# A change to a kernel

A Trainium2 kernel in Tile for eight cores. Each change is traced through the code before it is run; then its result is given, and at the end why.

## The inputs

From the reference program:

~~~python
kernel_name = 'mk_recurrent_d1_jaxref_r8_e57d2d'
~~~

The reference program's inputs, by name, type and shape, before any split over the cores:

~~~text
L0_attn_x: bfloat16 [1, 1024, 256]
L0_attn_Wq: bfloat16 [256, 256]
L0_attn_Wk: bfloat16 [256, 256]
L0_attn_Wv: bfloat16 [256, 256]
L0_attn_Wo: bfloat16 [256, 256]
L0_attn_lambda_q1: bfloat16 [16]
L0_attn_lambda_k1: bfloat16 [16]
L0_attn_lambda_q2: bfloat16 [16]
L0_attn_lambda_k2: bfloat16 [16]
L0_attn_g: bfloat16 [32]
L0_ffn_gate_w: bfloat16 [16, 256]
L0_ffn_expert_bias: bfloat16 [16]
L0_ffn_w1: bfloat16 [16, 256, 176]
L0_ffn_w2: bfloat16 [16, 176, 256]
L0_ffn_w3: bfloat16 [16, 256, 176]
L0_ffn_sw1: bfloat16 [256, 352]
L0_ffn_sw2: bfloat16 [352, 256]
L0_ffn_sw3: bfloat16 [256, 352]
~~~

## The kernel

This version passes the check below. Lines that stand in the diff are not repeated here, as marked.

~~~python
import math
import concourse.bass as bass
from concourse import mybir
F32 = mybir.dt.float32
BF = mybir.dt.bfloat16
# ... lines 6 to 344 stand in the diff
~~~

## The check

Each version is built for the chip and then run in the instruction-level simulator with its race detector on. The run must end, and the outputs must be finite and agree with the reference within bounds. A version can fail by a data race, a semaphore race, a deadlock, NaN or inf, wrong values, a read of memory that it has not written, or a refusal by the build. The simulator fills memory that was never written with NaN and refuses most reads of bytes that still belong to an earlier tile. Tile gives a tile its slot at its first write; tiles of one tag take their slots in the order in which the code first writes them, while other ready work may be reordered; a deadlock over slots is found when the kernel is built. The race detector takes semaphore waits and drains, with what follows from them, as order. Queue order serves between TensorE's matmuls and transposes, except in the row-tile case below; on another engine it does not order a compute instruction's write after an earlier compute instruction's read, whatever the distance. It also counts as data races, when nothing orders them, two engines on one PSUM bank and 32-partition quadrant, reads included; two matmuls from different row tiles of one tiling mode into one bank and quadrant; and two Pool instructions in which different Q7 cores both read or both write the same 16 partitions, the cores being counted from each operand's start partition. A wait on an engine's compute instruction covers its earlier compute instructions. Most reads of SBUF or PSUM bytes last written under another tensor's name are refused, padding included.

## Change 1, to the kernel above

~~~diff
--- before.py
+++ after.py
@@ -6,339 +6,357 @@
 ALU = mybir.AluOpType
 ACTF = mybir.ActivationFunctionType
 AX = mybir.AxisListType
+ET = mybir.EngineType
 LAMBDA_INIT = 0.8 - 0.6 * math.exp(-0.3 * 12)
 EPS = 1e-5
 NEG = -1.0e30
 GROUPS = [list(range(8))]
 def input_shard_spec():
-    cores = ("core_a", "core_b", "hbm")
-    return {
-        "L0_attn_Wq": (None, cores),
-        "L0_attn_Wk": (None, cores),
-        "L0_attn_Wv": (None, cores),
-    }
-def bc(ap, pos, n):
-    v = ap.unsqueeze(pos)
-    shape = list(v.shape)
-    shape[pos] = n
-    return v.to_broadcast(shape)
+    return {"L0_attn_x": (None, ("core_a", "core_b", "hbm"), None)}
 def kernel(tc, ins, outs):
     nc = tc.nc
+    out = outs[0]
     ins = {k: v[tuple(slice(None) for _ in v.shape)] for k, v in ins.items()}
     x = ins["L0_attn_x"]
-    out = outs[0]
     V, A, T, G, S = nc.vector, nc.scalar, nc.tensor, nc.gpsimd, nc.sync
     with (
         tc.sbuf_pool(name="sb", bufs=1) as sb,
         tc.psum_pool(name="ps", bufs=1) as ps,
+        tc.manual_schedule(engines={ET.PE, ET.Activation, ET.DVE, ET.Pool, ET.SP}),
     ):
-        def big():
-            return ps.tile([128, 1024], F32, tag="big", bufs=2, name="big")
-        def sm(dt=F32, n=512):
-            return ps.tile([128, n], dt, tag="sm", bufs=2, name="sm")
-        xt = sb.tile([128, 8, 256], BF, name="xt")
-        xo = sb.tile([128, 256], BF, name="xo")
-        pid = S.partition_id()
-        xr = x[0].rearrange("(b p) d -> p b d", p=128)
-        S.dma_start(out=xt[:, 0:4, :], in_=xr[:, 0:4, :])
-        A.dma_start(out=xt[:, 4:8, :], in_=xr[:, 4:8, :])
-        S.dma_start(out=xo[:], in_=x[0][bass.ds(pid * 128, 128), :])
-        wq = sb.tile([128, 2, 32], BF, name="wq")
-        wk = sb.tile([128, 2, 32], BF, name="wk")
-        wv = sb.tile([128, 2, 32], BF, name="wv")
-        for t, n in ((wk, "L0_attn_Wk"), (wq, "L0_attn_Wq"), (wv, "L0_attn_Wv")):
-            G.dma_start(out=t[:], in_=ins[n].rearrange("(p k) c -> p k c", k=2))
-        gw = sb.tile([16, 256], BF, name="gw")
-        G.dma_start(out=gw[:], in_=ins["L0_ffn_gate_w"])
-        w1 = sb.tile([128, 16, 2, 176], BF, name="w1")
-        w3 = sb.tile([128, 16, 2, 176], BF, name="w3")
-        sw1 = sb.tile([128, 2, 352], BF, name="sw1")
-        sw3 = sb.tile([128, 2, 352], BF, name="sw3")
-        w2 = sb.tile([128, 22, 256], BF, name="w2")
-        sw2 = sb.tile([128, 3, 256], BF, name="sw2")
-        wo = sb.tile([128, 2, 256], BF, name="wo")
-        for q in range(4):
-            e = slice(4 * q, 4 * q + 4)
-            S.dma_start(out=w1[:, e], in_=ins["L0_ffn_w1"][e].rearrange("e (p k) c -> p e k c", k=2))
-            S.dma_start(out=w3[:, e], in_=ins["L0_ffn_w3"][e].rearrange("e (p k) c -> p e k c", k=2))
-        S.dma_start(out=sw1[:], in_=ins["L0_ffn_sw1"].rearrange("(p k) c -> p k c", k=2))
-        S.dma_start(out=sw3[:], in_=ins["L0_ffn_sw3"].rearrange("(p k) c -> p k c", k=2))
+        def tile(shape, dt, name, **kw):
+            return sb.tile(shape, dt, name=name, **kw)
+        def sm(name, dt=F32, n=512):
+            return ps.tile([128, n], dt, tag="sm", bufs=3, name=name)
+        def after(inst, dep, why):
+            tc.add_manual_dep(inst.ins, dep.ins.name,
+                              mybir.DependencyInfo(mybir.DependencyClass.Sync, mybir.DependencyReason.DATA),
+                              reason=why)
+        xo = tile([128, 256], BF, "xo")
+        wq = tile([128, 2, 256], BF, "wq")
+        wk = tile([128, 2, 256], BF, "wk")
+        wv = tile([128, 2, 256], BF, "wv")
+        gw = tile([16, 256], BF, "gw")
+        biasb = tile([128, 16], BF, "biasb")
+        w1 = tile([128, 16, 2, 176], BF, "w1")
+        w3 = tile([128, 16, 2, 176], BF, "w3")
+        sw1 = tile([128, 2, 352], BF, "sw1")
+        sw3 = tile([128, 2, 352], BF, "sw3")
+        w2 = tile([128, 22, 256], BF, "w2")
+        sw2 = tile([128, 3, 256], BF, "sw2")
+        wo = tile([128, 2, 256], BF, "wo")
+        lamv = tile([128, 4, 16], BF, "lamv")
+        gv = tile([128, 1], BF, "gv")
+        ident = tile([128, 128], BF, "ident")
+        ones = tile([128, 128], BF, "ones")
+        epsc = tile([128, 1], F32, "epsc")
+        expo = tile([128, 8], F32, "expo")
+        warm = tile([128, 512], BF, "warm")
+        srcQ = tile([128, 4, 128], BF, "srcQ")
+        srcK = tile([128, 4, 128], BF, "srcK")
+        srcV = tile([128, 8, 33], BF, "srcV")
+        qa = tile([64, 8, 128], BF, "qa")
+        ka = tile([64, 8, 128], BF, "ka")
+        vA = tile([128, 8, 33], BF, "vA")
+        os_ = tile([128, 8, 32], BF, "os_")
+        orx = tile([128, 8, 32], BF, "orx")
+        hb = tile([128, 25 * 128], BF, "hb")
+        def pk(name, e=None):
+            s = ins[name] if e is None else ins[name][e]
+            if e is None:
+                return s.rearrange("(p k) c -> p k c", k=2)
+            return s.rearrange("e (p k) c -> p e k c", k=2)
+        A.dma_start(out=wk[:], in_=pk("L0_attn_Wk"))
+        S.dma_start(out=xo[:], in_=x[0])
+        S.dma_start(out=wq[:], in_=pk("L0_attn_Wq"))
+        A.dma_start(out=wv[:], in_=pk("L0_attn_Wv"))
+        S.dma_start(out=gw[:], in_=ins["L0_ffn_gate_w"])
+        S.dma_start(out=biasb[:], in_=ins["L0_ffn_expert_bias"].partition_broadcast(128))
+        def load_pair(g):
+            e = slice(2 * g, 2 * g + 2)
+            return (S.dma_start(out=w1[:, e], in_=pk("L0_ffn_w1", e)),
+                    S.dma_start(out=w3[:, e], in_=pk("L0_ffn_w3", e)))
+        for g in range(3):
+            load_pair(g)
+        V.memset(warm[:], 0.0)
+        V.memset(epsc[:], EPS)
+        V.memset(expo[:], -0.5)
+        V.memset(srcK[:], 1.0)
+        V.memset(srcV[:], 1.0)
+        V.memset(hb[:, 3168:3200], 0.0)
+        G.memset(ident[:], 0.0)
+        G.affine_select(out=ident[:], in_=ident[:], compare_op=ALU.not_equal, fill=1.0,
+                        base=0, pattern=[[-1, 128]], channel_multiplier=1)
+        G.memset(ones[:], 1.0)
+        pw = ps.tile([128, 1024], F32, tag="sp", bufs=2, name="pw")
+        for i in range(7):
+            T.matmul(pw[:, 0:512], lhsT=warm[:, 0:128], rhs=warm[:], start=True, stop=True)
+        with tc.collective(replica_groups=GROUPS, shared_outs=[qa[:], ka[:], vA[:]], sems=3) as cc:
+            st = tile([128, 6], F32, "st")
+            mv = tile([128, 2], F32, "mv")
+            rstd = tile([128, 1], F32, "rstd")
+            xn = tile([128, 256], BF, "xn")
+            xoT = tile([128, 2, 128], BF, "xoT")
+            xrT = tile([128, 2, 128], BF, "xrT")
+            gT = tile([128, 2, 16], BF, "gT")
+            prt = sm("prt", BF, 1024)
+            for k in range(2):
+                T.transpose(prt[:, 128 * k : 128 * k + 128], xo[:, k::2], ident[:])
+            V.bn_stats(out=st[:], in_=xo[:])
+            V.bn_aggr(out=mv[:], in_=st[:])
+            A.activation(rstd[:], mv[:, 1:2], ACTF.Sqrt, bias=epsc[:])
+            V.reciprocal(rstd[:], rstd[:])
+            V.tensor_scalar(out=xn[:], in0=xo[:], scalar1=mv[:, 0:1], scalar2=rstd[:],
+                            op0=ALU.subtract, op1=ALU.mult)
+            A.copy(xrT[:], prt[:, 0:256].rearrange("p (k t) -> p k t", k=2))
+            pt = sm("pt", BF, 1024)
+            for k in range(2):
+                T.transpose(pt[:, 128 * k : 128 * k + 128], xn[:, k::2], ident[:])
+            V.tensor_copy(xoT[:], pt[:, 0:256].rearrange("p (k t) -> p k t", k=2))
+            pqk = ps.tile([128, 1024], F32, tag="sp", bufs=2, name="pqk")
+            for i, w in ((2, wk), (3, wk), (0, wq), (1, wq)):
+                wr = w[:].rearrange("p k (h s d) -> p k h s d", h=8, s=2)
+                o0 = 512 * (i // 2) + 128 * (i % 2)
+                for k in range(2):
+                    T.matmul(pqk[:, o0 : o0 + 128], lhsT=wr[:, k, :, i % 2, :],
+                             rhs=xoT[:, k, :], start=(k == 0), stop=(k == 1))
+            pv = sm("pv")
+            for k in range(2):
+                T.matmul(pv[:, 0:256], lhsT=xoT[:, k, :], rhs=wv[:, k, :], start=(k == 0), stop=(k == 1))
+            qv = srcQ[:].rearrange("p (s z) t -> p z s t", z=2)
+            kv = srcK[:].rearrange("p (s z) t -> p z s t", z=2)
+            kcp = V.tensor_copy(kv[:, 0], pqk[:, 512:768].rearrange("p (s t) -> p s t", s=2))
+            A.copy(qv[:, 0], pqk[:, 0:256].rearrange("p (s t) -> p s t", s=2))
+            for s in range(2):
+                V.scalar_tensor_tensor(out=srcQ[:, 2 * s + 1, :], in0=srcK[:, 2 * s, :], scalar=-1.0,
+                                       in1=pqk[:, 128 * s : 128 * s + 128], op0=ALU.mult, op1=ALU.mult)
+            A.copy(srcV[:, :, 0:32], pv[:, 0:256].rearrange("p (h d) -> p h d", h=8))
+            pat = "R (S a) c t -> S (c a) R t"
+            ik = cc.remote_dma_broadcast_einops(ka[:], srcK[:], remote_sem=cc.sems[0], rearrange=pat)
+            iq = cc.remote_dma_broadcast_einops(qa[:], srcQ[:], remote_sem=cc.sems[1], rearrange=pat)
+            iv = cc.remote_dma_broadcast_einops(vA[:], srcV[:], remote_sem=cc.sems[2], rearrange="R p S f -> S p R f")
+            cc.wait_inc(cc.sems[0], ik, acquire=[ka[:]])
+            cc.wait_inc(cc.sems[1], iq, acquire=[qa[:]])
+            cc.wait_inc(cc.sems[2], iv, acquire=[vA[:]])
+        first = True
+        for g in range(3, 8):
+            d = load_pair(g)
+            if first:
+                after(d[0], kcp, "weights behind the exchange")
+                first = False
+        S.dma_start(out=sw1[:], in_=pk("L0_ffn_sw1"))
+        S.dma_start(out=sw3[:], in_=pk("L0_ffn_sw3"))
         w2f = ins["L0_ffn_w2"].rearrange("e h d -> (e h) d").rearrange("(k p) d -> p k d", p=128)
-        S.dma_start(out=w2[:, 0:11], in_=w2f[:, 0:11])
-        S.dma_start(out=w2[:, 11:22], in_=w2f[:, 11:22])
+        S.dma_start(out=w2[:, 0:8], in_=w2f[:, 0:8])
+        S.dma_start(out=w2[:, 8:16], in_=w2f[:, 8:16])
+        S.dma_start(out=w2[:, 16:22], in_=w2f[:, 16:22])
         S.dma_start(out=sw2[:, 0:2], in_=ins["L0_ffn_sw2"][0:256].rearrange("(k p) d -> p k d", p=128))
         S.dma_start(out=sw2[0:96, 2], in_=ins["L0_ffn_sw2"][256:352])
         S.dma_start(out=wo[:], in_=ins["L0_attn_Wo"].rearrange("(k p) c -> p k c", p=128))
-        lamv = sb.tile([128, 4, 16], BF, name="lamv")
         for i, n in enumerate(("q1", "k1", "q2", "k2")):
             G.dma_start(out=lamv[:, i, :], in_=ins["L0_attn_lambda_" + n].partition_broadcast(128))
-        gv = sb.tile([128, 1], BF, name="gv")
         for i in range(4):
             G.dma_start(out=gv[32 * i : 32 * i + 32, :], in_=ins["L0_attn_g"].unsqueeze(1))
-        biasb = sb.tile([128, 16], BF, name="biasb")
-        G.dma_start(out=biasb[:], in_=ins["L0_ffn_expert_bias"].partition_broadcast(128))
-        ident = sb.tile([128, 128], BF, name="ident")
-        G.memset(ident[:], 0.0)
-        G.affine_select(out=ident[:], in_=ident[:], compare_op=ALU.not_equal, fill=1.0,
-                        base=0, pattern=[[-1, 128]], channel_multiplier=1)
-        cmask = sb.tile([128, 128], BF, name="cmask")
-        G.memset(cmask[:], 0.0)
-        G.affine_select(out=cmask[:], in_=cmask[:], compare_op=ALU.is_ge, fill=NEG,
-                        base=0, pattern=[[-1, 128]], channel_multiplier=1)
-        ones = sb.tile([128, 128], BF, name="ones")
-        G.memset(ones[:], 1.0)
-        NM = sb.tile([128, 8 * 128 + 128], BF, name="NM")
-        G.memset(NM[:], 0.0)
-        kT = sb.tile([128, 1024], BF, name="kT")
-        qT = sb.tile([128, 1024], BF, name="qT")
-        wqp = sb.tile([128, 2, 128], BF, name="wqp")
-        wkp = sb.tile([128, 2, 128], BF, name="wkp")
-        V.memset(wqp[:], 0.0)
-        V.memset(wkp[:], 0.0)
-        vA = sb.tile([128, 8, 33], BF, name="vA")
-        G.memset(vA[:], 1.0)
-        epsc = sb.tile([128, 1], F32, name="epsc")
-        G.memset(epsc[:], EPS)
-        expo = sb.tile([128, 8], F32, name="expo")
-        G.memset(expo[:], -0.5)
-        for h in range(2):
-            V.tensor_copy(wqp[:, :, 64 * h : 64 * h + 16], wq[:, :, 16 * h : 16 * h + 16])
-            V.tensor_copy(wkp[:, :, 64 * h : 64 * h + 16], wk[:, :, 16 * h : 16 * h + 16])
-        st = sb.tile([128, 9, 6], F32, name="st")
-        mv = sb.tile([128, 9, 2], F32, name="mv")
-        rstd = sb.tile([128, 9, 1], F32, name="rstd")
-        nbias = sb.tile([128, 9, 1], F32, name="nbias")
-        xn = sb.tile([128, 9, 256], BF, name="xn")
-        for grp in ((0, 1, 2, 3), (4, 5, 6, 7), (8,)):
-            for b in grp:
-                src = xo[:] if b == 8 else xt[:, b, :]
-                V.bn_stats(out=st[:, b, :], in_=src)
-                V.bn_aggr(out=mv[:, b, :], in_=st[:, b, :])
-            sl = slice(grp[0], grp[-1] + 1)
-            A.activation(rstd[:, sl, :], mv[:, sl, 1:2], ACTF.Sqrt, bias=epsc[:])
-            V.reciprocal(rstd[:, sl, :], rstd[:, sl, :])
-            for b in grp:
-                src = xo[:] if b == 8 else xt[:, b, :]
-                V.tensor_scalar(out=xn[:, b, :], in0=src, scalar1=mv[:, b, 0:1], scalar2=rstd[:, b, :],
-                                op0=ALU.subtract, op1=ALU.mult)
-        xT = sb.tile([128, 2, 1024], BF, name="xT")
-        xoT = sb.tile([128, 2, 128], BF, name="xoT")
-        xrT = sb.tile([128, 2, 128], BF, name="xrT")
-        for half in range(2):
-            pt = ps.tile([128, 2, 4, 128], BF, tag="big", bufs=2, name="pt")
-            for j in range(4):
-                for k in range(2):
-                    T.transpose(pt[:, k, j, :], xn[:, 4 * half + j, k::2], ident[:])
-            for k in range(2):
-                V.tensor_copy(xT[:, k, 512 * half : 512 * half + 512], pt[:, k].rearrange("p a b -> p (a b)"))
-        pq = big()
-        pk = big()
-        for c in range(2):
-            cs = slice(512 * c, 512 * c + 512)
-            for k in range(2):
-                T.matmul(pk[:, cs], lhsT=wkp[:, k, :], rhs=xT[:, k, cs], start=(k == 0), stop=(k == 1))
-            for k in range(2):
-                T.matmul(pq[:, cs], lhsT=wqp[:, k, :], rhs=xT[:, k, cs], start=(k == 0), stop=(k == 1))
-            A.copy(kT[:, cs], pk[:, cs])
-            V.tensor_copy(qT[:, cs], pq[:, cs])
-        G.memset(kT[32:64, :], 1.0)
-        G.memset(kT[96:128, :], 1.0)
-        pv = sm()
-        for b in range(8):
-            for k in range(2):
-                T.matmul(pv[:, 32 * b : 32 * b + 32], lhsT=xT[:, k, 128 * b : 128 * b + 128],
-                         rhs=wv[:, k, :], start=(k == 0), stop=(k == 1))
-        V.tensor_copy(vA[:, :, 0:32], pv[:, 0:256].rearrange("p (b d) -> p b d", b=8))
-        for j in range(8):
-            n = 128 * (j + 1)
-            for h in range(2):
-                r = slice(64 * h, 64 * h + 32)
-                sp = big()
-                for c in range(0, n, 512):
-                    w = min(512, n - c)
-                    last = c + w == n
-                    T.matmul(sp[:, c : c + w], lhsT=qT[r, 128 * j : 128 * j + 128], rhs=kT[r, c : c + w],
-                             start=True, stop=not last, skip_group_check=True)
-                    if last:
-                        T.matmul(sp[:, n - 128 : n], lhsT=ident[:], rhs=cmask[:], start=False, stop=True, skip_group_check=True)
-                o = 129 * j + 32 + 64 * h
-                V.tensor_reduce(out=NM[:, o : o + 1], in_=sp[:, 0:n], axis=AX.X, op=ALU.max, negate=True)
-        pe = big()
-        for c in range(2):
-            cs = slice(512 * c, 512 * c + 512)
-            for k in range(2):
-                T.matmul(pe[:, cs], lhsT=wqp[:, k, :], rhs=xT[:, k, cs], start=(k == 0), stop=False, skip_group_check=True)
-            for j in range(4 * c, 4 * c + 4):
-                T.matmul(pe[:, 128 * j : 128 * j + 128], lhsT=NM[:, 128 * j : 128 * j + 128], rhs=ident[:],
-                         start=False, stop=(j % 4 == 3), skip_group_check=True)
-            qTa = sb.tile([128, 512], BF, name=f"qTa{c}")
-            if c == 0:
-                qa0 = qTa
-                A.copy(qTa[:], pe[:, cs])
-            else:
-                qa1 = qTa
-                V.tensor_copy(qTa[:], pe[:, cs])
-        O = [ps.tile([128, 8, 33], F32, name=f"O{h}") for h in range(2)]
-        for i in range(8):
-            for h in range(2):
-                r = slice(64 * h, 64 * h + 64)
-                n = 1024 - 128 * i
-                sp = big()
-                t = 128 * i
-                while t < 1024:
-                    w = min(512, 512 * (t // 512 + 1) - t)
-                    o = t - 128 * i
-                    w = min(w, 512 * (o // 512 + 1) - o)
-                    qa = (qa0, qa1)[t // 512]
-                    T.matmul(sp[:, o : o + w], lhsT=kT[r, 128 * i : 128 * i + 128], rhs=qa[r, t % 512 : t % 512 + w],
-                             start=True, stop=True, skip_group_check=True)
-                    t += w
-                P = sb.tile([128, 1024], BF, tag="P", bufs=4, name="P")
-                A.activation(P[:, 0:n], sp[:, 0:n], ACTF.Exp, scale=0.25)
-                G.affine_select(out=P[:, 0:128], in_=P[:, 0:128], compare_op=ALU.is_ge, fill=0.0,
-                                base=0, pattern=[[1, 128]], channel_multiplier=-1)
-                for j in range(i, 8):
-                    T.matmul(O[h][:, j, :], lhsT=P[:, 128 * (j - i) : 128 * (j - i) + 128], rhs=vA[:, i, :],
-                             start=(i == 0 and j == 0), stop=(i == 7), skip_group_check=True)
-        lm = sb.tile([128, 2, 16], F32, name="lm")
-        ls = sb.tile([128, 2, 1], F32, name="ls")
-        lam = sb.tile([128, 1], F32, name="lam")
-        lv = lamv[:].rearrange("p (a b) d -> p a b d", b=2)
-        V.tensor_mul(lm[:], lv[:, :, 0, :], lv[:, :, 1, :])
-        V.tensor_reduce(out=ls[:], in_=lm[:], axis=AX.X, op=ALU.add)
-        A.activation(ls[:], ls[:], ACTF.Exp)
-        V.tensor_scalar(out=lam[:], in0=ls[:, 1, :], scalar1=ls[:, 0, :], scalar2=-LAMBDA_INIT,
-                        op0=ALU.subtract, op1=ALU.add)
-        rl = sb.tile([128, 2, 8, 1], F32, name="rl")
-        on = sb.tile([128, 2, 8, 32], F32, name="on")
-        for h in range(2):
-            V.reciprocal(rl[:, h], O[h][:, :, 32:33])
-            if h == 1:
-                V.tensor_scalar(out=rl[:, 1], in0=rl[:, 1], scalar1=lam[:], scalar2=None, op0=ALU.mult)
-            V.tensor_tensor(out=on[:, h], in0=O[h][:, :, 0:32], in1=rl[:, h].to_broadcast([128, 8, 32]), op=ALU.mult)
-        od = sb.tile([128, 8, 32], F32, name="od")
-        osq = sb.tile([128, 8, 32], F32, name="osq")
-        ms = sb.tile([128, 8], F32, name="ms")
-        V.tensor_add(od[:], on[:, 0], on[:, 1])
-        V.tensor_mul(osq[:], od[:], od[:])
-        V.tensor_reduce(out=ms[:], in_=osq[:], axis=AX.X, op=ALU.add)
-        V.tensor_scalar(out=ms[:], in0=ms[:], scalar1=1.0 / 32, scalar2=EPS, op0=ALU.mult, op1=ALU.add)
-        rms = sb.tile([128, 8], F32, name="rms")
-        G.tensor_tensor(out=rms[:], in0=ms[:], in1=expo[:], op=ALU.pow)
-        os_ = sb.tile([128, 8, 32], BF, name="os_")
-        V.tensor_tensor(out=os_[:], in0=od[:], in1=rms[:].unsqueeze(2).to_broadcast([128, 8, 32]), op=ALU.mult)
-        orx = sb.tile([128, 8, 32], BF, name="orx")
-        with tc.collective(replica_groups=GROUPS, shared_outs=[orx[:]], sems=1) as cc:
-            (recv,) = cc.sems
-            inc = cc.remote_dma_broadcast_einops(orx[:], os_[:], remote_sem=recv, rearrange="R p S f -> S p R f")
-            cc.wait_inc(recv, inc, acquire=[orx[:]])
-        pt = ps.tile([128, 4, 128], BF, tag="sm", bufs=2, name="pt2")
+        pg = sm("pg", BF, 1024)
         for k in range(2):
-            T.transpose(pt[:, k, :], xn[:, 8, k::2], ident[:])
-            T.transpose(pt[:, 2 + k, :], xo[:, k::2], ident[:])
-        V.tensor_copy(xoT[:], pt[:, 0:2])
-        V.tensor_copy(xrT[:], pt[:, 2:4])
-        pg = ps.tile([128, 2, 128], BF, tag="sm", bufs=2, name="pg")
-        gT = sb.tile([128, 2, 16], BF, name="gT")
-        for k in range(2):
-            T.transpose(pg[:, k, 0:16], gw[:, k::2], ident[0:16, 0:16])
-        V.tensor_copy(gT[:], pg[:, :, 0:16])
-        pl = sm()
+            T.transpose(pg[:, 16 * k : 16 * k + 16], gw[:, k::2], ident[0:16, 0:16])
+        V.tensor_copy(gT[:], pg[:, 0:32].rearrange("p (k e) -> p k e", k=2))
+        pl = sm("pl")
         for k in range(2):
             T.matmul(pl[:, 0:16], lhsT=xrT[:, k, :], rhs=gT[:, k, :], start=(k == 0), stop=(k == 1))
         for k in range(2):
             T.matmul(pl[:, 16:32], lhsT=ones[:], rhs=gT[:, k, :], start=(k == 0), stop=(k == 1))
-        gsum = sb.tile([128, 16], F32, name="gsum")
-        lg = sb.tile([128, 16], F32, name="lg")
-        V.tensor_scalar(out=gsum[:], in0=pl[:, 16:32], scalar1=mv[:, 8, 0:1], scalar2=None, op0=ALU.mult)
+        gsum = tile([128, 16], F32, "gsum")
+        lg = tile([128, 16], F32, "lg")
+        hr = tile([128, 1], F32, "hr")
+        sc = tile([128, 16], F32, "sc")
+        sel = tile([128, 16], F32, "sel")
+        gs = tile([128, 8], F32, "gs")
+        m8 = tile([128, 8], F32, "m8")
+        gm = tile([128, 4], F32, "gm")
+        mk = tile([128, 16], F32, "mk")
+        m8b = tile([128, 8], F32, "m8b")
+        cw = tile([128, 16], F32, "cw")
+        cs_ = tile([128, 1], F32, "cs_")
+        V.memset(gs[:], NEG)
+        V.tensor_scalar(out=hr[:], in0=rstd[:], scalar1=0.5, scalar2=None, op0=ALU.mult)
+        V.tensor_scalar(out=gsum[:], in0=pl[:, 16:32], scalar1=mv[:, 0:1], scalar2=None, op0=ALU.mult)
         V.tensor_tensor(out=lg[:], in0=pl[:, 0:16], in1=gsum[:], op=ALU.subtract)
-        hr = sb.tile([128, 1], F32, name="hr")
-        V.tensor_scalar(out=hr[:], in0=rstd[:, 8, :], scalar1=0.5, scalar2=None, op0=ALU.mult)
-        sc = sb.tile([128, 16], F32, name="sc")
         A.activation(sc[:], lg[:], ACTF.Tanh, scale=hr[:])
         V.tensor_scalar(out=sc[:], in0=sc[:], scalar1=0.5, scalar2=0.5, op0=ALU.mult, op1=ALU.add)
-        sel = sb.tile([128, 16], F32, name="sel")
         V.tensor_add(sel[:], sc[:], biasb[:])
-        gs = sb.tile([128, 8], F32, name="gs")
-        V.memset(gs[:], NEG)
         V.tensor_reduce(out=gs[:, 0:4], in_=sel[:].rearrange("p (g e) -> p g e", g=4), axis=AX.X, op=ALU.max)
-        m8 = sb.tile([128, 8], F32, name="m8")
         V.max(out=m8[:], in_=gs[:])
-        gm = sb.tile([128, 4], F32, name="gm")
         V.tensor_scalar(out=gm[:], in0=gs[:, 0:4], scalar1=m8[:, 1:2], scalar2=None, op0=ALU.is_ge)
         V.tensor_scalar(out=gm[:], in0=gm[:], scalar1=-1.0, scalar2=1.0e30, op0=ALU.add, op1=ALU.mult)
-        mk = sb.tile([128, 16], F32, name="mk")
         V.tensor_tensor(out=mk[:].rearrange("p (g e) -> p g e", g=4), in0=sel[:].rearrange("p (g e) -> p g e", g=4),
                         in1=gm[:].unsqueeze(2).to_broadcast([128, 4, 4]), op=ALU.add)
-        m8b = sb.tile([128, 8], F32, name="m8b")
         V.max(out=m8b[:], in_=mk[:])
-        cw = sb.tile([128, 16], F32, name="cw")
-        cs_ = sb.tile([128, 1], F32, name="cs_")
-        V.scalar_tensor_tensor(out=cw[:], in0=mk[:], scalar=m8b[:, 3:4], in1=sc[:], op0=ALU.is_ge, op1=ALU.mult, accum_out=cs_[:])
+        V.scalar_tensor_tensor(out=cw[:], in0=mk[:], scalar=m8b[:, 3:4], in1=sc[:], op0=ALU.is_ge, op1=ALU.mult,
+                               accum_out=cs_[:])
         V.reciprocal(cs_[:], cs_[:])
         V.tensor_scalar(out=cw[:], in0=cw[:], scalar1=cs_[:], scalar2=0.5, op0=ALU.mult, op1=ALU.mult)
-        hb = sb.tile([128, 25 * 128], BF, name="hb")
-        V.memset(hb[:, 3168:3200], 0.0)
-        for g in range(9):
-            pa = sm()
-            pb = sm()
+        def ffn_group(g):
+            pa = sm("pa")
+            pb = sm("pb")
             for k in range(2):
                 for pp, w, sw in ((pa, w1, sw1), (pb, w3, sw3)):
                     rhs = w[:, 2 * g : 2 * g + 2, k, :] if g < 8 else sw[:, k, :]
                     o_ = pp[:, 0:352].rearrange("p (a b) -> p a b", a=2) if g < 8 else pp[:, 0:352]
                     T.matmul(o_, lhsT=xoT[:, k, :], rhs=rhs, start=(k == 0), stop=(k == 1))
-            th = sb.tile([128, 352], BF, tag="th", bufs=3, name="th")
-            u = sb.tile([128, 352], BF, tag="u", bufs=3, name="u")
+            th = tile([128, 352], BF, "th", tag="th", bufs=3)
+            u = tile([128, 352], BF, "u", tag="u", bufs=3)
             A.activation(th[:], pa[:, 0:352], ACTF.Tanh, scale=0.5)
             V.scalar_tensor_tensor(out=u[:], in0=th[:], scalar=1.0, in1=pa[:, 0:352], op0=ALU.add, op1=ALU.mult)
             hs = hb[:, 352 * g : 352 * g + 352]
             if g < 8:
                 for e in range(2):
-                    V.scalar_tensor_tensor(out=hs[:, 176 * e : 176 * e + 176], in0=u[:, 176 * e : 176 * e + 176],
-                                           scalar=cw[:, 2 * g + e : 2 * g + e + 1], in1=pb[:, 176 * e : 176 * e + 176],
-                                           op0=ALU.mult, op1=ALU.mult)
+                    c = slice(176 * e, 176 * e + 176)
+                    V.scalar_tensor_tensor(out=hs[:, c], in0=u[:, c], scalar=cw[:, 2 * g + e : 2 * g + e + 1],
+                                           in1=pb[:, c], op0=ALU.mult, op1=ALU.mult)
             else:
                 V.scalar_tensor_tensor(out=hs, in0=u[:], scalar=0.5, in1=pb[:, 0:352], op0=ALU.mult, op1=ALU.mult)
-        hT = sb.tile([128, 25, 128], BF, name="hT")
+        for g in range(3):
+            ffn_group(g)
+        lm = tile([128, 2, 16], F32, "lm")
+        ls = tile([128, 2, 1], F32, "ls")
+        nlam = tile([128, 1], F32, "nlam")
+        gsc = tile([128, 1], F32, "gsc")
+        wos = tile([128, 2, 256], BF, "wos")
+        def lam_part():
+            lv = lamv[:].rearrange("p (a b) d -> p a b d", b=2)
+            V.tensor_mul(lm[:], lv[:, :, 0, :], lv[:, :, 1, :])
+            V.tensor_reduce(out=ls[:], in_=lm[:], axis=AX.X, op=ALU.add)
+            A.activation(ls[:], ls[:], ACTF.Exp)
+            V.tensor_scalar(out=nlam[:], in0=ls[:, 1, :], scalar1=ls[:, 0, :], scalar2=-LAMBDA_INIT,
+                            op0=ALU.subtract, op1=ALU.add)
+            V.tensor_scalar(out=gsc[:], in0=gv[:], scalar1=0.5 * (1.0 - LAMBDA_INIT), scalar2=None, op0=ALU.mult)
+        units = []
         for q in range(4):
-            ks = list(range(8 * q, min(8 * q + 8, 25)))
-            pt3 = ps.tile([128, 8, 128], BF, tag="sm", bufs=2, name="pt3")
-            for k in ks:
-                T.transpose(pt3[:, k - 8 * q, :], hb[:, 128 * k : 128 * k + 128], ident[:])
-            (A.copy if q % 2 else V.tensor_copy)(hT[:, ks[0] : ks[-1] + 1, :], pt3[:, 0 : len(ks), :])
-        py = sm()
+            units.append((q, q))
+            units += [(q, i) for i in range(q)]
+        SP, P, O = {}, {}, {}
+        def scores(u):
+            q, i = units[u]
+            sp = ps.tile([128, 2, 512], F32, tag="sp", bufs=2, name="sp")
+            SP[u] = sp
+            for b in range(2):
+                kb = 2 * i + b
+                t0, n = (2 * q, 256) if not (q == i and b == 1) else (2 * q + 1, 128)
+                for s in range(2):
+                    r = slice(32 * s, 32 * s + 32)
+                    T.matmul(sp[:, s, 256 * b : 256 * b + n], lhsT=ka[r, kb, :],
+                             rhs=qa[r, t0 : t0 + n // 128, :], start=True, stop=True, skip_group_check=True)
+        def expo_(u):
+            q, i = units[u]
+            p = tile([128, 2, 512], BF, "P", tag="P", bufs=3)
+            P[u] = p
+            w = 384 if q == i else 512
+            A.activation(p[:, :, 0:w], SP[u][:, :, 0:w], ACTF.Exp, scale=0.25)
+            if q == i:
+                d = p[:].rearrange("p s (b c) -> p s b c", b=2)[:, :, :, 0:128]
+                G.affine_select(out=d, in_=d, compare_op=ALU.is_ge, fill=0.0, base=0,
+                                pattern=[[0, 2], [0, 2], [1, 128]], channel_multiplier=-1)
+        def pvmul(u):
+            q, i = units[u]
+            if i == q:
+                O[q] = ps.tile([128, 2, 2, 33], F32, tag="O", bufs=1, name="O")
+            first = i == q
+            last_i = q - 1 if q > 0 else q
+            todo = [(s, b, j) for s in range(2) for b in range(2) for j in range(2) if not (i == q and b == 1 and j == 0)]
+            for n, (s, b, j) in enumerate(todo):
+                c = 256 * b + 128 * (j if not (i == q and b == 1) else 0)
+                T.matmul(O[q][:, j, s, :], lhsT=P[u][:, s, c : c + 128], rhs=vA[:, 2 * i + b, :],
+                         start=(first and n == 0), stop=(i == last_i and n == len(todo) - 1), skip_group_check=True)
+        def post(q):
+            o = O[q]
+            rl = tile([128, 2, 2, 1], F32, "rl", tag="rl", bufs=2)
+            on = tile([128, 2, 2, 32], F32, "on", tag="on", bufs=2)
+            od = tile([128, 2, 32], F32, "od", tag="od", bufs=2)
+            sq = tile([128, 2, 32], F32, "sq", tag="sq", bufs=2)
+            ms = tile([128, 2], F32, "ms", tag="ms", bufs=2)
+            V.reciprocal(rl[:], o[:, :, :, 32:33])
+            V.tensor_tensor(out=on[:].rearrange("p a b c -> p (a b) c"), in0=o[:, :, :, 0:32].rearrange("p a b c -> p (a b) c"),
+                            in1=rl[:].rearrange("p a b c -> p (a b) c").to_broadcast([128, 4, 32]), op=ALU.mult)
+            V.scalar_tensor_tensor(out=od[:], in0=on[:, :, 1, :], scalar=nlam[:], in1=on[:, :, 0, :], op0=ALU.mult, op1=ALU.add)
+            V.tensor_mul(sq[:], od[:], od[:])
+            V.tensor_reduce(out=ms[:], in_=sq[:], axis=AX.X, op=ALU.add)
+            G.tensor_scalar(out=ms[:], in0=ms[:], scalar1=1.0 / 32, scalar2=EPS, op0=ALU.mult, op1=ALU.add)
+            G.tensor_tensor(out=ms[:], in0=ms[:], in1=expo[:, 0:2], op=ALU.pow)
+            return od, ms
+        def post2(q, od, ms):
+            V.tensor_tensor(out=os_[:, 2 * q : 2 * q + 2, :], in0=od[:],
+                            in1=ms[:].unsqueeze(2).to_broadcast([128, 2, 32]), op=ALU.mult)
+        hT = tile([128, 25, 128], BF, "hT")
+        def htrans(k0, k1, eng):
+            p3 = sm("pt3", BF, 1024)
+            for k in range(k0, k1):
+                T.transpose(p3[:, 128 * (k - k0) : 128 * (k - k0) + 128], hb[:, 128 * k : 128 * k + 128], ident[:])
+            d = hT[:, k0:k1, :]
+            s = p3[:, 0 : 128 * (k1 - k0)].rearrange("p (k t) -> p k t", t=128)
+            (V.tensor_copy if eng is V else A.copy)(d, s)
+        with tc.collective(replica_groups=GROUPS, shared_outs=[orx[:]], sems=1) as cc:
+            scores(0)
+            scores(1)
+            sched = {2: 3, 3: 4, 4: 5, 5: 6, 6: 7, 7: 8}
+            pend = None
+            for u in range(10):
+                q, i = units[u]
+                expo_(u)
+                if u == 0:
+                    lam_part()
+                if u in sched:
+                    ffn_group(sched[u])
+                if u + 2 < 10:
+                    scores(u + 2)
+                pvmul(u)
+                if u in (0, 2, 5, 9):
+                    pend = (q, *post(q))
+                    if u == 9:
+                        post2(*pend)
+                        pend = None
+                elif pend is not None:
+                    post2(*pend)
+                    pend = None
+                if u == 6:
+                    htrans(0, 8, V)
+                if u == 8:
+                    htrans(8, 16, V)
+            (recv,) = cc.sems
+            inc = cc.remote_dma_broadcast_einops(orx[:], os_[:], remote_sem=recv, rearrange="R p S f -> S p R f")
+            cc.wait_inc(recv, inc, acquire=[orx[:]])
+        htrans(16, 25, V) if False else None
+        htrans(16, 22, A)
+        htrans(22, 25, V)
+        py = ps.tile([128, 512], F32, tag="sp", bufs=2, name="py")
         for k in range(25):
             if k < 22:
                 T.matmul(py[:, 0:256], lhsT=hT[:, k, :], rhs=w2[:, k, :], start=(k == 0), stop=False)
             else:
                 m = 128 if k < 24 else 96
                 T.matmul(py[:, 0:256], lhsT=hT[0:m, k, :], rhs=sw2[0:m, k - 22, :], start=False, stop=(k == 24))
-        tg = sb.tile([128, 256], F32, name="tg")
-        gg = sb.tile([128, 256], F32, name="gg")
+        tg = tile([128, 256], F32, "tg")
+        gg = tile([128, 256], F32, "gg")
+        V.tensor_scalar(out=wos[:], in0=wo[:], scalar1=gsc[:], scalar2=None, op0=ALU.mult)
         A.activation(tg[:], py[:, 0:256], ACTF.Tanh, scale=0.5)
         V.scalar_tensor_tensor(out=gg[:], in0=tg[:], scalar=1.0, in1=py[:, 0:256], op0=ALU.add, op1=ALU.mult)
-        gsc = sb.tile([128, 1], F32, name="gsc")
-        V.tensor_scalar(out=gsc[:], in0=gv[:], scalar1=0.5 * (1.0 - LAMBDA_INIT), scalar2=None, op0=ALU.mult)
-        wos = sb.tile([128, 2, 256], BF, name="wos")
-        V.tensor_scalar(out=wos[:], in0=wo[:], scalar1=gsc[:], scalar2=None, op0=ALU.mult)
-        po = ps.tile([128, 2, 128], BF, tag="big", bufs=2, name="po")
-        of = orx[:].rearrange("p r f -> p (r f)")
-        oT = sb.tile([128, 2, 128], BF, name="oT")
-        for k in range(2):
-            T.transpose(po[:, k, :], of[:, 128 * k : 128 * k + 128], ident[:])
-        V.tensor_copy(oT[:], po[:])
-        psx = big()
-        for k in range(2):
-            T.matmul(psx[:, 0:256], lhsT=oT[:, k, :], rhs=wos[:, k, :], start=(k == 0), stop=(k == 1))
-        fin = sb.tile([128, 256], BF, name="fin")
-        sg = sb.tile([128, 256], F32, name="sg")
-        V.tensor_tensor(out=sg[:], in0=psx[:, 0:256], in1=gg[:], op=ALU.mult)
-        V.tensor_add(fin[:], sg[:], xo[:])
-        every = sb.tile([128, 8, 256], BF, name="every")
+        every = tile([128, 8, 256], BF, "every")
         with tc.collective(replica_groups=GROUPS, shared_outs=[every[:]], sems=1) as cc:
+            po = sm("po", BF, 1024)
+            of = orx[:].rearrange("p r f -> p (r f)")
+            oT = tile([128, 2, 128], BF, "oT")
+            for k in range(2):
+                T.transpose(po[:, 128 * k : 128 * k + 128], of[:, 128 * k : 128 * k + 128], ident[:])
+            V.tensor_copy(oT[:], po[:, 0:256].rearrange("p (k t) -> p k t", k=2))
+            psx = ps.tile([128, 512], F32, tag="sp", bufs=2, name="psx")
+            for k in range(2):
+                T.matmul(psx[:, 0:256], lhsT=oT[:, k, :], rhs=wos[:, k, :], start=(k == 0), stop=(k == 1))
+            fin = tile([128, 256], BF, "fin")
+            sg = tile([128, 256], F32, "sg")
+            V.tensor_tensor(out=sg[:], in0=psx[:, 0:256], in1=gg[:], op=ALU.mult)
+            V.tensor_add(fin[:], sg[:], xo[:])
             (recv,) = cc.sems
             inc = cc.remote_dma_broadcast_einops(every[:], fin[:], remote_sem=recv, repeat="R p f -> S p R f")
             cc.wait_inc(recv, inc, acquire=[every[:]])
         orow = out[0].rearrange("(r p) d -> p r d", p=128)
-        S.dma_start(out=orow[:, 0:4], in_=every[:, 0:4])
-        A.dma_start(out=orow[:, 4:8], in_=every[:, 4:8])
+        S.dma_start(out=orow, in_=every[:])
~~~

### Trace

1. Hunks in order.
- Header and `input_shard_spec`: x is split on its token axis and Wq/Wk/Wv are whole; `bc` goes; `ET` is added.
- Pools: `tc.manual_schedule` names five engines. PSUM tags become `sm` (3), `sp` (2) and `O` (1).
- Loads: full `wq/wk/wv`, `xo` from `x[0]`, three weight pairs early, the others behind `kcp` through `after`.
- Warm-up: seven matmuls into `pw`.
- First collective: layer norm, projections, `srcQ/srcK/srcV` sent to `qa/ka/vA` on three semaphores.
- Router and `ffn_group(0..2)`.
- Attention: `units`, `scores`, `expo_`, `pvmul`, `post`, `post2`, inside a second collective that sends `os_` to `orx`.
- Tail: `htrans`, `py`, third collective with `po`, `psx`, `every`; one output DMA.

2. Shapes under the new sharding. x of 1024 tokens over eight cores leaves `x[0]` as [128, 256], which fits `xo`. The old `wq` held 32 columns per core, two subheads of 16; the new view `(h s d)` with h=8, s=2, d=16 gives head h the same 32 columns. `wr[:, k, :, i % 2, :]` has 8*16 = 128 stationary columns, so output partition 16h+d belongs to head h. `pk` splits channels as 2p+k, and `xn[:, k::2]` matches that.

3. PSUM space. An `sp` tile is 1024 fp32 = 4 KiB, two banks, times two = 4. `sm` is one bank times three = 3. `O` holds 132 fp32, one bank. The sum is 8 of 8. `py` and `psx` at 512 fp32 fit within the `sp` slot. SBUF stays within about 208 KiB: the three large weight arrays are 11264 bytes each, as before.

4. `pqk` groups. The order is i=2, 3 (columns 512 and 640, second bank), then i=0, 1 (first bank). Does the second start in a bank destroy the first group? The Trainium skill's PSUM page says the first-matmul flag clears bits, not data. Group i=2 has finished before i=3 starts, so its data stay. V reads the second bank, A reads the first, then V reads the first; these same-bank pairs within one tile are serialised by Tile.

5. Exchange layout. `srcQ` as `(s z)` has planes 2s+z. Plane z=0 gets q by `A.copy`; plane z=1 gets -(q*k) from SBUF `srcK[:, 2*s, :]` and PSUM `pqk`, one PSUM input, legal. `srcK` z=1 stays 1.0 from the memset. Pattern `R (S a) c t -> S (c a) R t`: S=8, a=16, c=4, so the destination has 64 partitions, 8 ranks, 128 tokens, which equals `qa` and `ka`. Subhead s lies on partitions 32s..32s+31, matching `r = slice(32 * s, 32 * s + 32)`. Could the partition regrouping be mis-addressed? The skill's DMA page warns about non-leading dims that step partitions. How the einops helper splits the copy is not printed, so this remains a residual risk. `vA` uses the earlier pattern with f=33 and its column 32 is 1.0.

6. Meaning of the stabiliser. A score is q_i.k_j minus q_i.k_i. The subtracted part is one number per query, identical for all keys including its bf16 rounding, so it cancels on division by column 32. The diagonal term is near exp(0), so the sum cannot vanish. Can exp overflow? It would need a difference above about 350 before the 0.25 scale. With 16-dimensional heads and ordinary weight scales that is remote, but the input scale is not printed.

7. Row tiles in `scores`. K=32 at partition 0 and at 32 makes two row tiles. `sp[:, 0]` is one bank and `sp[:, 1]` the next, so no two row tiles meet in one bank. Within a bank b=0 writes 0..255 and b=1 writes 256..511, or 256..383 on a diagonal unit; each is a single matmul with start, so nothing has to accumulate. The bank is handed over only after the activation has read it.

8. Units by hand: (0,0); (1,1),(1,0); (2,2),(2,0),(2,1); (3,3),(3,0),(3,1),(3,2). Ends are u=0, 2, 5, 9, equal to the `post` tuple.
- u=0, diagonal: `w = 384`, all written. The select covers 0..127 and 256..383, value c-p >= 0 keeps keys not after the query; those are blocks (0,0) and (1,1). `pvmul` skips b=1, j=0 and takes c=256 for b=1, j=1.
- u=4, (2,0): w=512, c = 256b+128j, keys 0 and 1, tokens 4 and 5. All present.
- u=9, (3,2): `last_i` is 2, so stop lands on the last matmul.
Does one start per `O` tile suffice? M=128 clears the bank in all four quadrants; later matmuls find clear bits and overwrite, then add. Yes.

9. Slots under fixed order. `pw` and `pqk` hold `sp`; `scores(0)` follows `pw`, `scores(1)` follows reads of `pqk`. `scores(u + 2)` is written after `expo_(u)`, which frees its slot. `O[1]` first appears at u=1, after `post(0)`. `py` takes u=8's slot and `psx` u=9's. `sm` runs prt, pt, pv, pg, pl, then pa and pb per group, with pt3 and po later, and each tile's readers stand before the third next first write. `P` has three buffers and is used at once. No tile waits for a release written later.

10. `hb` and `hT`. `htrans(0, 8)` at u=6 needs columns below 1024, groups 0..2. `htrans(8, 16)` at u=8 needs below 2048; groups 0..5 reach 2112. The tail needs group 8, emitted at u=7, plus the memset of 3168..3199. 22*128 = 2816 = 8*352, so the `w2`/`sw2` boundary is right. `htrans(16, 25, V) if False` never runs.

11. Post-processing. `nlam` is exp(k2q2) - exp(k1q1) - LAMBDA_INIT, the negated lambda, and `od = on1 * nlam + on0`. The merge of `a b` has steps 66 and 33, so it is regular. The new Pool instructions all start at partition 0, so each core keeps its own partitions. Every pair (2q, 2q+1) of `os_` is written by `post2`: pending ones at u=1, 3, 6 and the last at u=9 itself, before the send.

12. Waits. Is there a cycle from `after`? The load of g=3 depends on `kcp`, and the loads that `kcp` needs, `wk` and `xo`, stand earlier on A and S. If the argument order meant the reverse, `kcp` would depend on a later DMA. The form `inst.ins, dep.ins.name` with reason "weights behind the exchange" fits the forward reading, but the builder's code is not printed. `lamv` and `gv` are loaded on Pool before `lam_part`. The second and third collectives write only fresh tiles `orx` and `every`, and their sends follow all their sources in program order, so all cores meet them in one order.

13. Weighing. No certain fault was found. The riskiest new access is the partition regrouping of `srcK` into `ka`, whose shapes close with `rearrange=pat` and whose arrival is closed by `cc.wait_inc(cc.sems[0], ik, acquire=[ka[:]])`. Left over are the helper's unseen handling of `(c a)`, the dependency direction and the range of exp. The forecast is that the version passes.

Verdict before the run: it passes the check (chance of passing: 77 in 100).

### Result

The version was refused by the build.

~~~text
AssertionError: matmul: the stationary operand (lhsT) lowers to [[512, 128], [32, 8], [1, 16]], which must be a [K, M] pattern with exactly one free dimension (got 3 dims including the partition dim); slice or rearrange lhsT so its free dims merge (the compiler back end: "RHS AP can only have one free dimension")
~~~

## Trying a fix

The message refuses a `lhsT` that lowers to [[512, 128], [32, 8], [1, 16]]. The first pair is 128 partitions over the row of `wk` or `wq`, 2*256 = 512 elements. The change loads whole weights and slices `wr[:, k, :, i % 2, :]`: eight heads 32 apart, each with 16 adjacent columns. A block ends after 16 elements and the next starts 32 on, so the two free dims cannot merge, although they hold 8*16 = 128 columns, the count at which step 2 stopped. All four `pqk` groups are built this way. A repair can supply 128 adjacent columns for each `k` and subhead. Slicing alone cannot do so, and changing the head order would disturb `srcQ` and `srcK`; a packed SBUF copy keeps both. The other printed `lhsT` operands have one free dim.

~~~diff
--- before.py
+++ after.py
@@ -115,9 +115,14 @@
             V.tensor_copy(xoT[:], pt[:, 0:256].rearrange("p (k t) -> p k t", k=2))
             pqk = ps.tile([128, 1024], F32, tag="sp", bufs=2, name="pqk")
-            for i, w in ((2, wk), (3, wk), (0, wq), (1, wq)):
+            wks = tile([128, 2, 2, 128], BF, "wks")
+            wqs = tile([128, 2, 2, 128], BF, "wqs")
+            for ws, w in ((wks, wk), (wqs, wq)):
                 wr = w[:].rearrange("p k (h s d) -> p k h s d", h=8, s=2)
+                for s in range(2):
+                    V.tensor_copy(ws[:, s, :, :].rearrange("p k (h d) -> p k h d", h=8), wr[:, :, :, s, :])
+            for i, w in ((2, wks), (3, wks), (0, wqs), (1, wqs)):
                 o0 = 512 * (i // 2) + 128 * (i % 2)
                 for k in range(2):
-                    T.matmul(pqk[:, o0 : o0 + 128], lhsT=wr[:, k, :, i % 2, :],
+                    T.matmul(pqk[:, o0 : o0 + 128], lhsT=w[:, i % 2, k, :],
                              rhs=xoT[:, k, :], start=(k == 0), stop=(k == 1))
             pv = sm("pv")
~~~

Each stationary operand becomes 128 adjacent columns, in the same head order, so `pqk` keeps its layout. Four vector copies stand before the matmuls and wait only for the early loads of `wk` and `wq`, so no cycle arises. The two tiles add 2 KiB per partition. The build had not got past these matmuls: the `(c a)` regrouping in the exchange, the direction of `after` and the races of the attention part are still untested and carry most of the risk. Chance of passing: 62 in 100.

The patched version passed the check.

The run confirms that packing the weights cures the fault and that nothing it hid fails the check; the patched version was not run on a chip. The exp range is shown only for the inputs drawn. It gives up reading `wk` and `wq` directly. The forecast's "wait only for the early loads" is false: on the vector engine the copies also stand behind `V.tensor_copy(xoT[:], ...)`, and `pqk` waits for them.

## Why change 1 failed

The deciding rule comes from the build's message: a stationary operand may have one free dimension beside the partitions. A legal number of columns does not help when their steps do not merge. Before the change the core's two subheads were copied by `V.tensor_copy` into the zeroed tiles `wqp` and `wkp`, at columns 0 and 64, and `lhsT=wqp[:, k, :]` was one run of 128 adjacent elements. That copy placed the subheads on the wanted partitions; it also left the operand with one free dimension.

On a chip. The build refuses this version, so no program exists and nothing reaches a chip.

The trace in hindsight. Step 2 went wrong. It counted "8*16 = 128 stationary columns" and checked which head each column feeds, but did not write the steps. It took a right count for a legal operand, although the steps can be read from the printed view. The removed code copied the weights into place before slicing `wqp[:, k, :]`; no step asked what form the operand would have without that copy.

Step 13 therefore ranked the send of `srcK` as the riskiest access. That send, the `after` dependency and the exp expression are unchanged in the patched version, so none of them failed its check.

To carry over. When a rearranged or sliced view is passed as `lhsT`, write out the view's steps and counts after indexing and check that the free dimensions merge into one; the column count alone does not show it.
